# A change to a kernel

A Trainium2 kernel in raw Bass. Each change is traced through the code before it is run; then its result is given, and at the end why.

## The inputs

From the reference program:

~~~python
kernel_name = 'mk_decoder_postln_d1_seqx_r8_4bc967'
~~~

The reference program's inputs, by name, type and shape:

~~~text
x: float32 [32, 64, 512]
ctx_4096: float32 [32, 64, 512]
L0_xattn_Wq: float32 [512, 64]
L0_xattn_Wk: float32 [512, 64]
L0_xattn_Wv: float32 [512, 64]
L0_xattn_Wo: float32 [64, 512]
L0_xattn_bo: float32 [64]
L0_xattn_g: float32 [1, 64, 1]
L0_ffn_w_gate: float32 [1376, 512]
L0_ffn_w_up: float32 [1376, 512]
L0_ffn_w_down: float32 [512, 1376]
~~~

## The kernel

This version passes the check below. Parts that the changes do not touch are left out, as marked.

~~~python
import itertools
import math
from contextlib import ExitStack
import concourse.bass as bass
from concourse import mybir
from concourse.bass import ds
ALU = mybir.AluOpType
ACT = mybir.ActivationFunctionType
F32 = mybir.dt.float32
BF16 = mybir.dt.bfloat16
FP8 = mybir.dt.float8e4
I32 = mybir.dt.int32
X = mybir.AxisListType.X
P = 128
class Chain:
    def __init__(self, eng, sem, wait_alone):
        self.eng, self.sem, self.wait_alone, self.count = eng, sem, wait_alone, 0
        self.before_loop = 0
    def link(self, ins, alone=False):
        self.count = self.count + 1
        ins.then_inc(self.sem, 1)
        if alone:
            self.wait_alone(self.eng, self.sem, self.before_loop + self.count)
        else:
            self.eng.wait_ge(self.sem, self.before_loop + self.count)
    def enter(self, i, per_turn):
        self.before_loop = i * per_turn + self.count
        self.per_turn, self.at_entry, self.count = per_turn, self.count, 0
    def leave(self, turns):
        assert self.count == self.per_turn, (self.count, self.per_turn)
        self.count = self.at_entry + turns * self.per_turn
        self.before_loop = 0
class Semaphores:
    pass
def decoder_kernel(nc, x, ctx_in, Wq, Wk, Wv, Wo, bo, g, w_gate, w_up, w_down, out):
    B, C, L = x.shape
    HID, DIM = Wq.shape
    DH = DIM
    HEADS = HID // DH
    FFN = w_gate.shape[0]
    GRP = 32
    T = B * C // P
    NJ = HID // P
    NT = L // P
    KT = L // P
    FT = (FFN + P - 1) // P
    FR = FFN - (FT - 1) * P
    GX, GH = L // GRP, FFN // GRP
    CH = [(0, 15 * GRP), (15 * GRP, 14 * GRP), (29 * GRP, 14 * GRP)]
    NC = len(CH)
    SCALE = float(DH) ** -0.5
    TINY = 2.0 ** math.floor(math.log2(1e-30))
    LG = L // 4
    CL = 8
    CHUNKS = LG // CL
    with ExitStack() as stack:
        def sb(name, shape, dt=F32):
            return stack.enter_context(nc.sbuf_tensor(name, shape, dt))
        def sem(name):
            return stack.enter_context(nc.semaphore(name))
        bank = [stack.enter_context(nc.psum_tensor(f"bank{i}", [P, 512], F32)) for i in range(8)]
        xt = sb("xt", [P, T, L])
        ident = sb("ident", [P, P])
        ident_bf = sb("ident_bf", [P, P], BF16)
        wg_area = sb("wg_area", [P, KT * FFN // 2])
        wgT = wg_area[:].bitcast(BF16).rearrange("p (k f) -> p k f", k=KT)
        wuT = sb("wuT", [P, KT, FFN], BF16)
        wdT = sb("wdT", [P, FT, L], BF16)
        WqT = sb("WqT", [P, 2, HID])
        WkT = sb("WkT", [P, 2, HID])
        Bs = sb("Bs", [P, NJ, P])
        bo_all = sb("bo_all", [P, C])
        g8 = sb("g8", [P, 1])
        minus_half = sb("minus_half", [P, 4])
        st6 = sb("st6", [P, 6])
        mv = sb("mv", [P, 2])
        carrier = sb("carrier", [1, 16], I32)
        eps_tile = sb("eps_tile", [P, 1])
        vare = sb("vare", [P, 1])
        rstd = sb("rstd", [P, 1])
        AREA = 29264
        big = sb("big", [P, AREA])
        off = 0
        def cut(n):
            nonlocal off
            off += n
            assert off <= AREA
            return big[:, off - n:off]
# ... lines 89 to 104 left out
        wqn = wg_area[:, 0:NJ * 3 * C].rearrange("p (t c) -> p t c", t=NJ)
        wkn = wg_area[:, NJ * 3 * C:NJ * 6 * C].rearrange("p (t c) -> p t c", t=NJ)
        wvn = wg_area[:, NJ * 6 * C:NJ * 7 * C].rearrange("p (t c) -> p t c", t=NJ)
        won = wg_area[0:C, NJ * 7 * C:NJ * 7 * C + HID]
        woT = wg_area[:, NJ * 7 * C + HID:NJ * 8 * C + HID].rearrange("p (t c) -> p t c", t=NJ)
        off = 0
        EK = cut(2 * NJ * L).rearrange("p (b j n) -> p b j n", b=2, j=NJ)
        EQ = cut(2 * NT * HID).rearrange("p (b i h) -> p b i h", b=2, i=NT)
        ET = cut(NT * HID).rearrange("p (i h) -> p i h", i=NT)
        PTs = cut(NJ * L).rearrange("p (j n) -> p j n", j=NJ)
        x1s = cut(L)
        ctxs = big[:, ctx_at:ctx_at + L]
        ctxT = cut(NT * P).rearrange("p (i c) -> p i c", i=NT)
        ATs = cut(HID)
        GTs = cut(NJ * C).rearrange("p (j o) -> p j o", j=NJ)
        Ysb = cut(NT * P).rearrange("p (i o) -> p i o", i=NT)
        Ysq = cut(NT * C).rearrange("p (i o) -> p i o", i=NT)
# ... lines 122 to 145 left out
        shift = cut(1)
        neg_mean = cut(1)
        zero = cut(1)
        s = Semaphores()
        s.consts = sem("consts")
        s.small_loaded = sem("small_loaded")
        s.w_scaled = sem("w_scaled")
        s.w_shifted = sem("w_shifted")
        s.w_clipped = sem("w_clipped")
        s.w_quantized = sem("w_quantized")
        s.w_transposed = sem("w_transposed")
        s.w_copied = sem("w_copied")
        s.proj_transposed = sem("proj_transposed")
        s.proj_copied = sem("proj_copied")
# ... lines 160 to 176 left out
        s.msg_ready = sem("msg_ready")
        s.msg_added = sem("msg_added")
        s.ln_var = sem("ln_var")
        s.ln_shift = sem("ln_shift")
        s.ln_rstd = sem("ln_rstd")
        s.x1_ready = sem("x1_ready")
        s.x1s_ready = sem("x1s_ready")
        s.ctx_loaded = sem("ctx_loaded")
        s.klog_ready = sem("klog_ready")
        s.qlog_ready = sem("qlog_ready")
        s.k_max_ready = sem("k_max_ready")
        s.k_exp_done = sem("k_exp_done")
        s.q_shifted = sem("q_shifted")
        s.q_exp_done = sem("q_exp_done")
        s.q_rec_ready = sem("q_rec_ready")
        s.p_ready = sem("p_ready")
# ... lines 193 to 206 left out
        s.y_normed = sem("y_normed")
# ... lines 208 to 211 left out
        s.x_shifted = sem("x_shifted")
# ... lines 213 to 233 left out
        DN = L // P
        GU = 2 * FT
        ITEMS = DN + GU
        EARLY = 6
        def w_part(h):
            return h // 2 % 2 if isinstance(h, int) and h < EARLY else 1
        def w_cols(h):
            return slice(L * w_part(h), L * w_part(h) + L)
        carriers = itertools.cycle(range(16))
        def wait_alone(dve, semaphore, value):
            dve.wait_ge(semaphore, value)
            if not isinstance(value, int):
                k = next(carriers)
                dve.memset(carrier[:, k:k + 1], 0)
        def x1_index(t):
            return 1 if isinstance(t, int) and t == 0 else 2 * t
        def x2_index(t):
            return 2 * T - 2 if isinstance(t, int) and t == T - 1 else 2 * t + 1
        def groups(a):
            return a.rearrange("p (g k) -> p g k", k=GRP)
        def spread(a, n):
            return a.unsqueeze(2).to_broadcast([a.shape[0], n, GRP])
        block = stack.enter_context(nc.Block())
        @block.sync
        def _(sp):
            sp.dma_start(wqn[:, :, C:2 * C], Wq.rearrange("(t p) c -> p t c", p=P)).then_inc(s.small_loaded, 16)
            sp.dma_start(wkn[:, :, C:2 * C], Wk.rearrange("(t p) c -> p t c", p=P)).then_inc(s.small_loaded, 16)
            sp.dma_start(wvn, Wv.rearrange("(t p) c -> p t c", p=P)).then_inc(s.small_loaded, 16)
            sp.dma_start(won, Wo).then_inc(s.small_loaded, 16)
            sp.dma_start(bo_all[:], bo.rearrange("(a c) -> a c", a=1).to_broadcast([P, C])).then_inc(s.small_loaded, 16)
            for h in range(2):
                sp.dma_start(g8[C * h:C * h + C, :], g.rearrange("a c b -> (a c) b")).then_inc(s.small_loaded, 16)
            def load_down(q):
                sp.dma_start(wst[:, q % 2], w_down[P * q:P * q + P, :]).then_inc(s.w_loaded[q % 2][0], 16)
            def load_gu(h, w, src):
                rows, cols = src.shape
                sp.dma_start(wst[0:rows, w, w_cols(h)], src).then_inc(s.w_loaded[w][w_part(h)], 16)
            for q in range(2):
                load_down(q)
            def load_x64(h):
                sp.dma_start(x64[C * h:C * h + C], x[:, :, L // 2 * h:L // 2 * (h + 1)].rearrange("b c l -> c b l")
                             ).then_inc(s.x_loaded, 16)
            def load_xq(j):
                sp.dma_start(xq[B * j:B * j + B], x[:, :, LG * j:LG * j + LG]).then_inc(s.x_loaded, 16)
            for q in range(2, DN):
                load_x64(q - 2)
                sp.wait_ge(s.w_clipped, q - 1)
                load_down(q)
            for h in range(EARLY + 2):
                if h < 4:
                    load_xq(h)
                    sp.wait_ge(s.w_clipped, DN - 1 + h % 2)
                else:
                    sp.wait_ge(s.w_clipped, DN + h - 3)
                load_gu(h, h % 2, (w_gate, w_up)[h % 2][P * (h // 2):P * (h // 2) + P, :])
            sp.dma_start(xt[:], x_tok).then_inc(s.xt_loaded, 16)
            with sp.Fori(EARLY // 2 + 1, FT - 1) as i:
                for w, src in enumerate((w_gate, w_up)):
                    sp.wait_ge(s.w_clipped, 2 * i + w + DN - 1)
                    load_gu(GU, w, src[ds(i * P, P), :])
            for w, src in enumerate((w_gate, w_up)):
                sp.wait_ge(s.w_clipped, ITEMS - 3 + w)
                load_gu(GU, w, src[(FT - 1) * P:FFN, :])
            sp.dma_start(ctxs, ctx_tok[0]).then_inc(s.ctx_loaded, 16)
            with sp.Fori(1, T) as t:
                sp.wait_ge(s.klog_ready, 8 * t)
                sp.wait_ge(s.ctxT_ready, t)
                sp.dma_start(ctxs, ctx_tok[t]).then_inc(s.ctx_loaded, 16)
            with sp.Fori(0, T) as t:
                sp.wait_ge(s.out_ready, t + 1)
                sp.dma_start(out_tok[t], xo).then_inc(s.out_stored, 16)
            sp.wait_ge(s.out_stored, 16 * T)
        @block.gpsimd
        def _(pool):
            ch = Chain(pool, s.pool_chain, wait_alone)
            ch.link(pool.memset(ident[:], 0.0))
            ch.link(pool.affine_select(out=ident[:], in_=ident[:], compare_op=ALU.not_equal, fill=1.0, base=0,
                                       pattern=[[-1, P]], channel_multiplier=1))
            pool.tensor_copy(ident_bf[:], ident[:]).then_inc(s.consts, 1)
            pool.memset(eps_tile[:], 1e-5).then_inc(s.consts, 1)
            pool.memset(xs_flat, 0.0).then_inc(s.consts, 1)
            pool.memset(pd_flat, 0.0).then_inc(s.consts, 1)
            pool.memset(minus_half[:], -0.5).then_inc(s.consts, 1)
            for w in (wqn, wkn):
                pool.memset(w[:, :, 0:C], 0.0).then_inc(s.consts, 1)
                pool.memset(w[:, :, 2 * C:3 * C], 0.0).then_inc(s.consts, 1)
            pool.wait_ge(s.small_loaded, 16 * 7)
            pool.tensor_scalar(g8[:], g8[:], float(C) ** 0.5, 1.0, ALU.mult, ALU.mult).then_inc(s.g8_ready, 1)
            def shift_w(q, slot, rows, cols):
                pool.wait_ge(s.w_scaled, q + 1)
                gr = (cols.stop - cols.start) // GRP
                src = groups(wst[0:rows, slot, cols])
                pool.tensor_tensor(src, src, spread(q_inv[0:rows, slot, 0:gr], gr),
                                   ALU.mult).then_inc(s.w_shifted, 1)
            def copy_q(c, k, first=False):
                if not first:
                    pool.wait_ge(s.msg_ready, 2 * c - 2)
                pool.tensor_copy(qs[:, k, :, 0].rearrange("p l c -> p c l"), xq[:, :, ds(CL * c, CL)]
                                 ).then_inc(s.qs_ready, 1)
            def norm_scores(c, k):
                pool.wait_ge(s.score_sums_ready, c + 1)
                pool.tensor_tensor(sc[:, k], sc[:, k], s_sum[:, k].unsqueeze(2).to_broadcast([P, CL, B]), ALU.mult
                                   ).then_inc(s.probs_ready, 1)
            for q in range(DN):
                shift_w(q, q % 2, P, slice(0, FFN))
            for h in range(EARLY):
                shift_w(DN + h, h % 2, P, w_cols(h))
            pool.wait_ge(s.x_loaded, 16 * 6)
            for c in range(2):
                copy_q(c, c, True)
# ... lines 344 to 349 left out
            for w in range(2):
                shift_w(ITEMS - 2 + w, w, FR, w_cols(GU))
            def ln_rsqrt(n):
                pool.wait_ge(s.ln_var, n + 1)
                ch.link(pool.tensor_tensor(vare[:], mv[:, 1:2], eps_tile[:], ALU.add))
                pool.tensor_tensor(rstd[:], vare[:], minus_half[:, 0:1], ALU.pow).then_inc(s.ln_rstd, 1)
            def norm_p(b, par):
                pool.wait_ge(s.q_rec_ready, b + 1)
                for i in range(NT):
                    e = EQ[:, par, i].rearrange("p (h d) -> p h d", d=DH)
                    r = qsum[:, par, HEADS * i:HEADS * (i + 1)].unsqueeze(2).to_broadcast([P, HEADS, DH])
                    pool.tensor_tensor(e, e, r, ALU.mult).then_inc(s.p_ready, 1)
            def shift_x(t):
                pool.wait_ge(s.x_scaled, t + 1)
                pool.tensor_tensor(groups(xy), groups(xt[:, t, :]), spread(xk[1], GX), ALU.mult
                                   ).then_inc(s.x_shifted, 1)
            def norm_y(b, par):
                y = Ysb[:, :, C * par:C * par + C]
                pool.wait_ge(s.y_biased, b + 1)
                pool.tensor_tensor(Ysq, y, y, ALU.mult).then_inc(s.y_squared, 1)
                pool.wait_ge(s.y_ss, b + 1)
                ch.link(pool.tensor_tensor(yrn, yss, minus_half[:], ALU.pow))
                pool.tensor_tensor(y, y, yrn.unsqueeze(2).to_broadcast([P, NT, C]), ALU.mult).then_inc(s.y_normed, 1)
            def slot(b, par, t, front=True, y=True):
                ahead = par == 0 and not (isinstance(t, int) and t == T - 1)
                if ahead:
                    ln_rsqrt(x1_index(t))
                if y:
                    norm_y(b - 1, 1 - par)
                if par == 1 and not (isinstance(t, int) and t == 0):
                    shift_x(t - 1)
                if ahead:
                    pool.wait_ge(s.qlog_ready, 8 * t + 8)
                    pool.wait_ge(s.x1_ready, t + 2)
                    pool.tensor_copy(x1s, xt[:, t + 1, :]).then_inc(s.x1s_ready, 1)
                if par == 0 and y:
                    ln_rsqrt(x2_index(t))
                if front:
                    norm_p(b + 1, 1 - par)
            ln_rsqrt(0)
            pool.wait_ge(s.x1_ready, 1)
            pool.tensor_copy(x1s, xt[:, 0, :]).then_inc(s.x1s_ready, 1)
            norm_p(0, 0)
            slot(0, 0, 0, y=False)
            slot(1, 1, 0)
            with pool.Fori(1, T - 1) as t:
                ch.enter(t - 1, 4)
                slot(2 * t, 0, t)
# ... lines 398 to 404 left out
            def ln_shift(t):
                n = 2 * T + t
                pool.wait_ge(s.ln_var, n + 1)
                pool.tensor_tensor(neg_mean, zero, mv[:, 0:1], ALU.subtract)
                ch.link(pool.tensor_tensor(vare[:], mv[:, 1:2], eps_tile[:], ALU.add))
                if not (isinstance(t, int) and t == 0):
                    pool.wait_ge(s.out_ready, t)
                ch.link(pool.tensor_tensor(rstd[:], vare[:], minus_half[:, 0:1], ALU.pow))
                pool.tensor_tensor(shift, neg_mean, rstd[:], ALU.mult).then_inc(s.ln_shift, 1)
            def scale_h(t):
                pool.wait_ge(s.h_inv_ready, t + 1)
                pool.tensor_tensor(groups(hy), groups(hh), spread(hk[1], GH), ALU.mult).then_inc(s.hy_ready, 1)
# ... lines 417 to 428 left out
        def _(dve):
            ch = Chain(dve, s.dve_chain, wait_alone)
            def group_scales(src, amax, inv, scale):
                ch.link(dve.tensor_reduce(amax, groups(src), X, ALU.max, apply_absolute_value=True))
                ch.link(dve.tensor_scalar(amax.bitcast(I32), amax.bitcast(I32), 0x7F800000, None, ALU.bitwise_and))
                ch.link(dve.tensor_scalar(scale, amax, TINY, 2.0 ** -7, ALU.max, ALU.mult))
                return dve.tensor_scalar(inv.bitcast(I32), scale.bitcast(I32), -1.0, float(254 << 23),
                                         ALU.mult, ALU.add)
            def to_fp8(o8, y):
                return dve.tensor_scalar(o8, y, 240.0, -240.0, ALU.min, ALU.max, saturate=False)
            def scale_w(q, slot, rows, cols, loaded):
                gr = (cols.stop - cols.start) // GRP
                dve.wait_ge(s.w_loaded[slot][cols.start // L], loaded)
                group_scales(wst[0:rows, slot, cols],
                             *(a[0:rows, slot, 0:gr] for a in (q_amax, q_inv, q_scale))).then_inc(s.w_scaled, 1)
            def quantize_w(q, slot, rows, cols, first=False):
                n = cols.stop - cols.start
                gr = n // GRP
                wait_alone(dve, s.w_shifted, q + 1)
                to_fp8(w8[0:rows, slot, 0:n], wst[0:rows, slot, cols]).then_inc(s.w_clipped, 1)
                wait_alone(dve, s.w_clipped, q + 1)
                if not first:
                    wait_alone(dve, s.w_transposed, q - 1)
                dve.tensor_tensor(groups(wbf[0:rows, slot, 0:n]), groups(w8[0:rows, slot, 0:n]),
                                  spread(q_scale[0:rows, slot, 0:gr], gr), ALU.mult).then_inc(s.w_quantized, 1)
            def early_loaded(h):
                return (16 * (DN // 2) + 16 * (h // 4 + 1)) if w_part(h) == 0 else 16 * ((h + 2) // 4)
            for q in range(2):
                scale_w(q, q, P, slice(0, FFN), 16)
            for q in range(DN):
                quantize_w(q, q % 2, P, slice(0, FFN), q < 2)
                if q + 2 < DN:
                    scale_w(q + 2, q % 2, P, slice(0, FFN), 32)
                else:
# ... lines 463 to 468 left out
            def shift_scores(c, k):
                dve.wait_ge(s.scores_ready, c + 1)
                scores = bank[k][:, 0:CL * B].rearrange("p (l m) -> p l m", m=B)
                ch.link(dve.tensor_reduce(s_max[:, k], scores, X, ALU.max))
                dve.tensor_tensor(sc[:, k], scores, s_max[:, k].unsqueeze(2).to_broadcast([P, CL, B]),
                                  ALU.subtract).then_inc(s.scores_shifted, 1)
            def probs(c, k):
                dve.wait_ge(s.exp_ready, c + 1)
                ch.link(dve.tensor_reduce(s_sum[:, k], sc[:, k], X, ALU.add))
                dve.reciprocal(s_sum[:, k], s_sum[:, k]).then_inc(s.score_sums_ready, 1)
            def transpose_probs(c, k, first=False):
                dve.wait_ge(s.probs_ready, c + 1)
                if not first:
                    dve.wait_ge(s.pd_ready, c - 1)
                dve.transpose(pT[:, k].rearrange("p l m -> p (l m)"),
                              sc[:, k].rearrange("p l m -> p (l m)")).then_inc(s.pT_ready, 1)
# ... lines 485 to 521 left out
            def ln_stats(src):
                ch.link(dve.bn_stats(st6[:], src), alone=True)
                dve.bn_aggr(mv[:], st6[:]).then_inc(s.ln_var, 1)
            def ln_apply(n, dst, src, stored=0):
                if not isinstance(stored, int) or stored:
                    dve.wait_ge(s.out_stored, stored)
                dve.wait_ge(s.ln_rstd, n + 1)
                return dve.tensor_scalar(dst, src, mv[:, 0:1], rstd[:], ALU.subtract, ALU.mult)
            def layernorm(n, dst, src, stored=0):
                ln_stats(src)
                return ln_apply(n, dst, src, stored)
# ... lines 533 to 544 left out
            def q_sum(b, par, i):
                dve.wait_ge(s.q_exp_done, 4 * b + i + 1)
                ch.link(dve.tensor_reduce(qsum[:, par, HEADS * i:HEADS * (i + 1)],
                                          EQ[:, par, i].rearrange("p (h d) -> p h d", d=DH), X, ALU.add))
            def q_recs(b, par):
                dve.reciprocal(qsum[:, par], qsum[:, par]).then_inc(s.q_rec_ready, 1)
            def bias_y(b, par):
                dve.wait_ge(s.y_ready, b + 1)
                dve.tensor_tensor(Ysb[:, :, C * par:C * par + C],
                                  bank[6][:, 0:NT * C].rearrange("p (i o) -> p i o", o=C),
                                  bo_all[:].unsqueeze(1).to_broadcast([P, NT, C]), ALU.add).then_inc(s.y_biased, 1)
            def sum_y(b):
                dve.wait_ge(s.y_squared, b + 1)
                ch.link(dve.tensor_reduce(yss, Ysq, X, ALU.add))
                dve.tensor_scalar(yss, yss, 1e-24, None, ALU.max).then_inc(s.y_ss, 1)
# ... lines 560 to 569 left out
            def add_y(t):
                dve.wait_ge(s.yT_ready, t + 1)
                dve.scalar_tensor_tensor(out=xt[:, t, :], in0=bank[7][:], scalar=g8[:, 0:1], in1=xt[:, t, :],
                                         op0=ALU.mult, op1=ALU.add).then_inc(s.x2_added, 1)
                wait_alone(dve, s.x2_added, t + 1)
                ln_stats(xt[:, t, :])
            def scale_x(t):
                wait_alone(dve, s.x2_ready, t + 1)
                group_scales(xt[:, t, :], *xk).then_inc(s.x_scaled, 1)
            def quantize_x(t):
                wait_alone(dve, s.x_shifted, t + 1)
                ch.link(to_fp8(x8, xy), alone=True)
                if not (isinstance(t, int) and t == 0):
                    wait_alone(dve, s.xq_ready, t)
                dve.tensor_tensor(groups(xqn), groups(x8), spread(xk[2], GX), ALU.mult).then_inc(s.xqn_ready, 1)
            def slot(b, par, t, front=True, y=True):
                even, ahead = par == 0, par == 0 and not (isinstance(t, int) and t == T - 1)
                f, fp = b + 1, 1 - par
                if front:
                    maxima(f, fp, 0)
                if ahead:
                    ln_stats(xt[:, t + 1, :])
                if front:
                    maxima(f, fp, 1)
                    q_sum(f, fp, 0)
                if ahead:
                    ln_apply(x1_index(t), xt[:, t + 1, :], xt[:, t + 1, :]).then_inc(s.x1_ready, 1)
                if y:
                    bias_y(b - 1, fp)
                if front:
                    q_sum(f, fp, 1)
                if y:
                    sum_y(b - 1)
                quantizes = not even and not (isinstance(t, int) and t == 0)
                if quantizes:
                    scale_x(t - 1)
                if front:
                    maxima(f, fp, 2)
                    q_sum(f, fp, 2)
                if even and y:
                    add_y(t - 1)
                if quantizes:
                    quantize_x(t - 1)
                if front:
                    maxima(f, fp, 3)
                    q_sum(f, fp, 3)
                    q_recs(f, fp)
                if even and y:
                    ln_apply(x2_index(t), xt[:, t - 1, :], xt[:, t - 1, :]).then_inc(s.x2_ready, 1)
                scale_g(b, par)
# ... lines 620 to 651 left out
            def quantize_h(t):
                wait_alone(dve, s.hy_ready, t + 1)
                ch.link(to_fp8(h8, hy), alone=True)
                if not (isinstance(t, int) and t == 0):
                    dve.wait_ge(s.hT_ready, 2 * t)
                wait_alone(dve, s.h_inv_ready, t + 1)
                dve.tensor_tensor(groups(hq), groups(h8), spread(hk[2], GH), ALU.mult).then_inc(s.hq_ready, 1)
            def add_down(t):
                dve.wait_ge(s.down_ready, t + 1)
                if not (isinstance(t, int) and t == 0):
                    wait_alone(dve, s.out_ready, t)
                ch.link(dve.tensor_tensor(yo, xt[:, t, :], bank[7][:], ALU.add), alone=True)
                ln_stats(yo)
# ... lines 665 to 674 left out
            ch.leave(T - 2)
            add_down(T - 1)
        @block.scalar
        def _(act):
            def copy(dst, src):
                return act.activation(dst, src, ACT.Copy)
            for w, dst in enumerate((WqT, WkT)):
                for par in range(2):
                    act.wait_ge(s.proj_transposed, 2 * w + par + 1)
                    copy(dst[:, par], bank[4 + 2 * w + par][:]).then_inc(s.proj_copied, 1)
            act.wait_ge(s.wo_transposed, 1)
            copy(woT, bank[4][:, 0:NJ * C].rearrange("p (t c) -> p t c", t=NJ)).then_inc(s.wo_copied, 1)
            act.wait_ge(s.b_ready, 1)
            for h in range(2):
                act.activation(Bs[:, :, C * h:C * h + C], bank[5 + h][:, 0:NJ * C].rearrange("p (j o) -> p j o", j=NJ),
                               ACT.Copy, scale=SCALE).then_inc(s.b_copied, 1)
            def copy_gu(q, w, rows, r0):
                act.wait_ge(s.w_transposed, q + 1)
                src = bank[2 + w][:].bitcast(BF16)[:, 0:KT * P].rearrange("p (k r) -> p k r", k=KT)
                copy((wgT, wuT)[w][:, :, r0], src[:, :, 0:rows]).then_inc(s.w_copied, 1)
            def copy_down(q, w):
                act.wait_ge(s.w_transposed, q + 1)
                lo = bank[2 * w][:].bitcast(BF16).rearrange("p (f o) -> p f o", o=P)
                hi = bank[2 * w + 1][:].bitcast(BF16).rearrange("p (f o) -> p f o", o=P)
                o0 = slice(P * q, P * q + P)
                copy(wdT[:, 0:8, o0], lo)
                copy(wdT[:, 8:FT - 1, o0], hi[:, 0:FT - 9])
                copy(wdT[0:FR, FT - 1, o0], hi[0:FR, FT - 9]).then_inc(s.w_copied, 1)
            for q in range(DN):
                copy_down(q, q % 2)
            for h in range(EARLY - 1):
                copy_gu(DN + h, h % 2, P, slice(h // 2 * P, h // 2 * P + P))
            act.wait_ge(s.consts, 9)
            act.wait_ge(s.x_loaded, 16 * 6)
            def copy_x(c, k):
                for h in range(2):
                    rows = slice(C * h, C * h + C)
                    src = x64[rows].rearrange("c n (j l) -> c n j l", j=2)[:, :, :, ds(c * CL, CL)]
                    last = copy(xs[rows, k, :, 2 * h:2 * h + 2].rearrange("c l j n -> c n j l"), src)
                last.then_inc(s.xs_ready, 1)
            def copy_q(c, k, first=False):
                if not first:
                    act.wait_ge(s.msg_ready, 2 * c - 2)
                copy(qs[:, k, :, 1].rearrange("p l c -> p c l"), xq[:, :, ds(CL * c, CL)]).then_inc(s.qs_copied, 1)
            def turn(i, copies=True):
                for k in range(2):
                    c = 2 * i + k
                    act.wait_ge(s.scores_shifted, c + 1)
                    act.activation(sc[:, k], sc[:, k], ACT.Exp, scale=float(C) ** -0.5).then_inc(s.exp_ready, 1)
                    if copies:
                        act.wait_ge(s.scores_ready, c + 1)
# ... lines 726 to 744 left out
            def exps(b, par, i):
                act.wait_ge(s.k_max_ready, 4 * b + i + 1)
                if i == 0 and not (isinstance(b, int) and b < 2):
                    act.wait_ge(s.kT_ready, 4 * b - 4)
                    act.wait_ge(s.gt_copied, 2 * b - 2)
                act.activation(EK[:, par, i], bank[i % 2][:], ACT.Exp, bias=kneg[:, par, i:i + 1],
                               accum_out=ksum[:, par, i:i + 1]).then_inc(s.k_exp_done, 1)
                act.wait_ge(s.q_shifted, 4 * b + i + 1)
                act.activation(EQ[:, par, i], EQ[:, par, i], ACT.Exp).then_inc(s.q_exp_done, 1)
            def copy_k(b, i):
                act.wait_ge(s.kT_ready, 4 * b + i + 1)
                if i == 0 and not (isinstance(b, int) and b == 0):
                    act.wait_ge(s.at_ready, b)
                copy(ET[:, i], bank[2 + i % 2][:]).then_inc(s.kT_copied, 1)
            def copy_p(b, j):
                act.wait_ge(s.pqT_ready, 4 * b + j + 1)
                if j == 0 and not (isinstance(b, int) and b == 0):
                    act.wait_ge(s.y_ready, b)
                copy(PTs[:, j], bank[2 + j % 2][:]).then_inc(s.pqT_copied, 1)
            def slot(b, par, t, front=True):
                late = not (isinstance(b, int) and b == 0)
                f, fp = b + 1, 1 - par
                rows = slice(C * par, C * par + C)
                for i in range(2):
                    copy_k(b, i)
                if front:
                    exps(f, fp, 0)
                if par == 0:
                    act.wait_ge(s.ctxT_ready, t + 1)
                    if late:
                        act.wait_ge(s.at_ready, 2 * t)
                    copy(ctxT, bank[7][:].rearrange("p (i c) -> p i c", i=NT)).then_inc(s.ctxT_copied, 1)
                if front:
                    exps(f, fp, 1)
                for i in range(2, 4):
                    copy_k(b, i)
                if front:
                    exps(f, fp, 2)
                for j in range(2):
                    copy_p(b, j)
                act.wait_ge(s.at_ready, b + 1)
                if late:
                    act.wait_ge(s.gt_ready, b)
                copy(ATs[rows], bank[6][rows, :]).then_inc(s.at_copied, 1)
                if front:
                    exps(f, fp, 3)
                for j in range(2, 4):
                    copy_p(b, j)
            def keep_xq(t):
                act.wait_ge(s.xqn_ready, t + 1)
                copy(xqb[:, t], xqn).then_inc(s.xq_ready, 1)
            for i in range(NT):
                exps(0, 0, i)
            slot(0, 0, 0)
            slot(1, 1, 0)
            with act.Fori(1, T - 1) as t:
                slot(2 * t, 0, t)
                slot(2 * t + 1, 1, t)
# ... lines 803 to 807 left out
            def copy_xT(t, k):
                act.wait_ge(s.xqT_ready, t + 1)
                copy(xqT[:, k], bank[0][:].bitcast(BF16)[:, 0:L].rearrange("p (k n) -> p k n", k=KT)
                     ).then_inc(s.xqT_copied, 1)
            def silu(t):
                for c, (c0, w) in enumerate(CH):
                    act.wait_ge(s.gu_ready, NC * t + c + 1)
                    if not (isinstance(t, int) and t == 0):
                        act.wait_ge(s.h_ready, NC * t + c + 1 - NC)
                    act.activation(hs[:, c0:c0 + w], bank[1 + c][:, 0:w], ACT.Silu).then_inc(s.silu_ready, 1)
# ... lines 818 to 826 left out
            def result(t):
                act.wait_ge(s.ln_shift, t + 1)
                if not (isinstance(t, int) and t == 0):
                    act.wait_ge(s.out_stored, 16 * t)
                act.activation(xo, yo, ACT.Identity, bias=shift, scale=rstd[:]).then_inc(s.out_ready, 1)
            def turn(t, first=False, k=0):
                silu(t)
                if not first:
                    copy_h(t - 1)
                if not (isinstance(t, int) and t == T - 1):
                    copy_xT(t + 1, 1 - k)
                if not first:
                    result(t - 1)
# ... lines 840 to 845 left out
            for k in range(2):
                turn(T - 2 + k, k=k)
            copy_h(T - 1)
            result(T - 1)
        @block.tensor
        def _(pe):
            pe.wait_ge(s.consts, 9)
            pe.wait_ge(s.small_loaded, 16 * 7)
            for w, src in enumerate((wqn, wkn)):
                for par in range(2):
                    for j in range(NJ):
                        last = pe.transpose(bank[4 + 2 * w + par][:, P * j:P * j + P],
                                            src[:, j, C - C * par:3 * C - C * par], ident[:])
                    last.then_inc(s.proj_transposed, 1)
            pe.wait_ge(s.proj_copied, 4)
            for j in range(NJ):
                last = pe.transpose(bank[4][:, C * j:C * j + C], won[:, P * j:P * j + P], ident[0:C, 0:C])
            last.then_inc(s.wo_transposed, 1)
            pe.wait_ge(s.wo_copied, 1)
            for h in range(2):
                rows = slice(C * h, C * h + C)
# ... lines 867 to 871 left out
            def transpose_gu(q, w, rows):
                pe.wait_ge(s.w_quantized, q + 1)
                pe.wait_ge(s.w_copied, q - 1)
                o = bank[2 + w][:].bitcast(BF16)
                for k in range(KT):
                    last = pe.transpose(o[:, P * k:P * k + rows], wbf[0:rows, w, P * k:P * k + P],
                                        ident_bf[0:rows, 0:rows])
                last.then_inc(s.w_transposed, 1)
# ... lines 880 to 935 left out
            def logits(b, par, t, i):
                late = i >= 2 or not (isinstance(b, int) and b == 0)
                if i == 0 and par == 0:
                    pe.wait_ge(s.ctx_loaded, 16 * t + 16)
                if late:
                    pe.wait_ge(s.k_exp_done, 4 * b + i - 1)
                pe.matmul(bank[i % 2][:], WkT[:, par, P * i:P * i + P], ctxs, start=True, stop=True
                          ).then_inc(s.klog_ready, 1)
                if i == 0 and par == 0:
                    pe.wait_ge(s.x1s_ready, t + 1)
                if late:
                    pe.wait_ge(s.q_shifted, 4 * b + i - 1)
                pe.matmul(bank[4 + i % 2][:], x1s[:, P * i:P * i + P], WqT[:, par], start=True, stop=True
                          ).then_inc(s.qlog_ready, 1)
            def transpose_k(b, par, i):
                if i == 0:
                    pe.wait_ge(s.k_exp_done, 4 * b + 4)
                if i >= 2:
                    pe.wait_ge(s.kT_copied, 4 * b + i - 1)
                elif not (isinstance(b, int) and b == 0):
                    pe.wait_ge(s.pqT_copied, 4 * b + i - 1)
                for j in range(NJ):
                    last = pe.transpose(bank[2 + i % 2][:, P * j:P * j + P], EK[:, par, j, P * i:P * i + P], ident[:])
                last.then_inc(s.kT_ready, 1)
# ... lines 960 to 969 left out
            def a_product(b, t, i):
                pe.wait_ge(s.kT_copied, 4 * b + i + 1)
                return pe.matmul(bank[6][:], ctxT[:, i], ET[:, i], start=(i == 0), stop=(i == NT - 1))
            def y_product(b):
                pe.wait_ge(s.gt_copied, 2 * b + 2)
                pe.wait_ge(s.pqT_copied, 4 * b + 4)
                for i in range(NT):
                    for j in range(NJ):
                        last = pe.matmul(bank[6][:, C * i:C * i + C], PTs[:, j, P * i:P * i + P], GTs[:, j],
                                         start=(j == 0), stop=(j == NJ - 1))
                last.then_inc(s.y_ready, 1)
            def transpose_y(t):
                pe.wait_ge(s.y_normed, 2 * t + 2)
                for i in range(NT):
                    last = pe.transpose(bank[7][:, P * i:P * i + P], Ysb[:, i], ident[:])
                last.then_inc(s.yT_ready, 1)
            def slot(b, par, t, front=True, y=True):
                f, fp = b + 1, 1 - par
                ft = t if par == 0 else t + 1
                rows = slice(C * par, C * par + C)
                if front:
                    logits(f, fp, ft, 0)
                for i in range(2):
                    transpose_k(b, par, i)
                if par == 0:
                    if y:
                        pe.wait_ge(s.gt_copied, 2 * b)
                    for i in range(NT):
                        last = pe.transpose(bank[7][:, P * i:P * i + P], ctxs[:, P * i:P * i + P], ident[:])
                    last.then_inc(s.ctxT_ready, 1)
                if front:
                    logits(f, fp, ft, 1)
                if y:
                    y_product(b - 1)
                for i in range(2, 4):
                    transpose_k(b, par, i)
                if par == 0:
                    pe.wait_ge(s.ctxT_copied, t + 1)
                if front:
                    logits(f, fp, ft, 2)
                if y:
                    pe.wait_ge(s.y_biased, b)
                for i in range(4):
                    last = a_product(b, t, i)
                last.then_inc(s.at_ready, 1)
                for j in range(2):
                    transpose_p(b, par, j)
                if par == 0 and y:
                    transpose_y(t - 1)
                if front:
                    logits(f, fp, ft, 3)
                for j in range(2, 4):
                    transpose_p(b, par, j)
                pe.wait_ge(s.at_copied, b + 1)
                if par == 0 and y:
                    pe.wait_ge(s.x2_added, t)
                if par == 1:
                    pe.wait_ge(s.gt_copied, 2 * b)
                for j in range(NJ):
                    last = pe.matmul(bank[7][:, P * j:P * j + P], ATs[rows, P * j:P * j + P], Bs[rows, j],
                                     start=True, stop=True)
                last.then_inc(s.gt_ready, 1)
# ... lines 1032 to 1042 left out
            def transpose_x(t):
                pe.wait_ge(s.xq_ready, t + 1)
                if not (isinstance(t, int) and t == 0):
                    pe.wait_ge(s.xqT_copied, t)
                o = bank[0][:].bitcast(BF16)
                for k in range(KT):
                    last = pe.transpose(o[:, P * k:P * k + P], xqb[:, t, P * k:P * k + P], ident_bf[:])
                last.then_inc(s.xqT_ready, 1)
# ... lines 1051 to 1081 left out
            def turn(t, k, first=False):
                gate_up(t, k)
                if not first:
                    transpose_h(t - 1)
                if not (isinstance(t, int) and t == T - 1):
                    transpose_x(t + 1)
                if not first:
                    down(t - 1)
# ... lines 1090 to 1100 left out
_INS = ["x", "ctx_4096", "L0_xattn_Wq", "L0_xattn_Wk", "L0_xattn_Wv", "L0_xattn_Wo", "L0_xattn_bo", "L0_xattn_g",
        "L0_ffn_w_gate", "L0_ffn_w_up", "L0_ffn_w_down"]
def kernel(**inputs):
# ... lines 1104 to 1108 left out
    for name in _INS:
        a = np.ascontiguousarray(inputs[name])
        arrays[f"in_{name}_dram"] = a
        args.append(nc.dram_tensor(f"in_{name}_dram", a.shape, mybir.dt.from_np(a.dtype), kind="ExternalInput").ap())
    out = nc.dram_tensor("out_0_dram", inputs["x"].shape, F32, kind="ExternalOutput").ap()
# ... lines 1114 to 1117 left out
~~~

## The check

Each version is built for the chip and then run in the instruction-level simulator with its race detector on. The run must end, and the outputs must be finite and agree with the reference within bounds. A version can fail by a data race, a semaphore race, a deadlock, NaN or inf, wrong values, a read of memory that it has not written, or a refusal by the build. The simulator fills memory that was never written with NaN and refuses most reads of bytes that still belong to an earlier tile. The race detector takes semaphore waits and drains, with what follows from them, as order. Queue order serves between TensorE's matmuls and transposes, except in the row-tile case below; on another engine it does not order a compute instruction's write after an earlier compute instruction's read, whatever the distance. It also counts as data races, when nothing orders them, two engines on one PSUM bank and 32-partition quadrant, reads included; two matmuls from different row tiles of one tiling mode into one bank and quadrant; and two Pool instructions in which different Q7 cores both read or both write the same 16 partitions, the cores being counted from each operand's start partition. A wait on an engine's compute instruction covers its earlier compute instructions. Most reads of SBUF or PSUM bytes last written under another tensor's name are refused, padding included.

## Change 1, to the kernel above

~~~diff
--- before.py
+++ after.py
@@ -8,9 +8,11 @@
 ACT = mybir.ActivationFunctionType
 F32 = mybir.dt.float32
 BF16 = mybir.dt.bfloat16
+FP16 = mybir.dt.float16
 FP8 = mybir.dt.float8e4
 I32 = mybir.dt.int32
 X = mybir.AxisListType.X
+XY = mybir.AxisListType.XY
 P = 128
 class Chain:
     def __init__(self, eng, sem, wait_alone):
@@ -66,11 +68,15 @@
         wgT = wg_area[:].bitcast(BF16).rearrange("p (k f) -> p k f", k=KT)
         wuT = sb("wuT", [P, KT, FFN], BF16)
         wdT = sb("wdT", [P, FT, L], BF16)
-        WqT = sb("WqT", [P, 2, HID])
+        Wqs = sb("Wqs", [P, HID])
+        Wq2 = sb("Wq2", [P, 2, HID], FP16)
+        q_scales = sb("q_scales", [P, 2])
         WkT = sb("WkT", [P, 2, HID])
         Bs = sb("Bs", [P, NJ, P])
         bo_all = sb("bo_all", [P, C])
         g8 = sb("g8", [P, 1])
+        ones = sb("ones", [1, P])
+        wq_max = sb("wq_max", [P, 2])
         minus_half = sb("minus_half", [P, 4])
         st6 = sb("st6", [P, 6])
         mv = sb("mv", [P, 2])
@@ -112,7 +118,9 @@
         EQ = cut(2 * NT * HID).rearrange("p (b i h) -> p b i h", b=2, i=NT)
         ET = cut(NT * HID).rearrange("p (i h) -> p i h", i=NT)
         PTs = cut(NJ * L).rearrange("p (j n) -> p j n", j=NJ)
-        x1s = cut(L)
+        x1n = cut(L)
+        x1d = cut(2 * L).rearrange("p (b l) -> p b l", b=2)
+        x1p = cut(L).bitcast(FP16).rearrange("p (b l) -> p b l", b=2)
         ctxs = big[:, ctx_at:ctx_at + L]
         ctxT = cut(NT * P).rearrange("p (i c) -> p i c", i=NT)
         ATs = cut(HID)
@@ -149,6 +157,14 @@
         s = Semaphores()
         s.consts = sem("consts")
         s.small_loaded = sem("small_loaded")
+        s.q_max_ready = sem("q_max_ready")
+        s.q_max_transposed = sem("q_max_transposed")
+        s.q_scales_ready = sem("q_scales_ready")
+        s.q_scales_spread = sem("q_scales_spread")
+        s.q_scales_copied = sem("q_scales_copied")
+        s.q_scaled = sem("q_scaled")
+        s.q_high_ready = sem("q_high_ready")
+        s.q_low_ready = sem("q_low_ready")
         s.w_scaled = sem("w_scaled")
         s.w_shifted = sem("w_shifted")
         s.w_clipped = sem("w_clipped")
@@ -180,7 +196,10 @@
         s.ln_shift = sem("ln_shift")
         s.ln_rstd = sem("ln_rstd")
         s.x1_ready = sem("x1_ready")
-        s.x1s_ready = sem("x1s_ready")
+        s.x1n_ready = sem("x1n_ready")
+        s.x1d_loaded = sem("x1d_loaded")
+        s.x1_high_ready = sem("x1_high_ready")
+        s.x1_split = sem("x1_split")
         s.ctx_loaded = sem("ctx_loaded")
         s.klog_ready = sem("klog_ready")
         s.qlog_ready = sem("qlog_ready")
@@ -256,7 +275,8 @@
         block = stack.enter_context(nc.Block())
         @block.sync
         def _(sp):
-            sp.dma_start(wqn[:, :, C:2 * C], Wq.rearrange("(t p) c -> p t c", p=P)).then_inc(s.small_loaded, 16)
+            for h in range(2):
+                sp.dma_start(wqn[:, :, C * h:C * h + C], Wq.rearrange("(t p) c -> p t c", p=P)).then_inc(s.small_loaded, 16)
             sp.dma_start(wkn[:, :, C:2 * C], Wk.rearrange("(t p) c -> p t c", p=P)).then_inc(s.small_loaded, 16)
             sp.dma_start(wvn, Wv.rearrange("(t p) c -> p t c", p=P)).then_inc(s.small_loaded, 16)
             sp.dma_start(won, Wo).then_inc(s.small_loaded, 16)
@@ -294,8 +314,15 @@
             for w, src in enumerate((w_gate, w_up)):
                 sp.wait_ge(s.w_clipped, ITEMS - 3 + w)
                 load_gu(GU, w, src[(FT - 1) * P:FFN, :])
+            def load_x1d(t):
+                sp.wait_ge(s.x1n_ready, t + 1)
+                for b in range(2):
+                    for h in range(2):
+                        sp.dma_start(x1d[C * h:C * h + C, b], x1n[C * b:C * b + C]).then_inc(s.x1d_loaded, 16)
             sp.dma_start(ctxs, ctx_tok[0]).then_inc(s.ctx_loaded, 16)
+            load_x1d(0)
             with sp.Fori(1, T) as t:
+                load_x1d(t)
                 sp.wait_ge(s.klog_ready, 8 * t)
                 sp.wait_ge(s.ctxT_ready, t)
                 sp.dma_start(ctxs, ctx_tok[t]).then_inc(s.ctx_loaded, 16)
@@ -314,10 +341,10 @@
             pool.memset(xs_flat, 0.0).then_inc(s.consts, 1)
             pool.memset(pd_flat, 0.0).then_inc(s.consts, 1)
             pool.memset(minus_half[:], -0.5).then_inc(s.consts, 1)
-            for w in (wqn, wkn):
-                pool.memset(w[:, :, 0:C], 0.0).then_inc(s.consts, 1)
-                pool.memset(w[:, :, 2 * C:3 * C], 0.0).then_inc(s.consts, 1)
-            pool.wait_ge(s.small_loaded, 16 * 7)
+            pool.memset(wkn[:, :, 0:C], 0.0).then_inc(s.consts, 1)
+            pool.memset(wkn[:, :, 2 * C:3 * C], 0.0).then_inc(s.consts, 1)
+            pool.memset(ones[:], 1.0).then_inc(s.consts, 1)
+            pool.wait_ge(s.small_loaded, 16 * 8)
             pool.tensor_scalar(g8[:], g8[:], float(C) ** 0.5, 1.0, ALU.mult, ALU.mult).then_inc(s.g8_ready, 1)
             def shift_w(q, slot, rows, cols):
                 pool.wait_ge(s.w_scaled, q + 1)
@@ -334,6 +361,8 @@
                 pool.wait_ge(s.score_sums_ready, c + 1)
                 pool.tensor_tensor(sc[:, k], sc[:, k], s_sum[:, k].unsqueeze(2).to_broadcast([P, CL, B]), ALU.mult
                                    ).then_inc(s.probs_ready, 1)
+            pool.wait_ge(s.q_high_ready, 1)
+            pool.tensor_tensor(Wq2[:, 1], Wqs[:], Wq2[:, 0], ALU.subtract).then_inc(s.q_low_ready, 1)
             for q in range(DN):
                 shift_w(q, q % 2, P, slice(0, FFN))
             for h in range(EARLY):
@@ -353,6 +382,15 @@
                 pool.wait_ge(s.ln_var, n + 1)
                 ch.link(pool.tensor_tensor(vare[:], mv[:, 1:2], eps_tile[:], ALU.add))
                 pool.tensor_tensor(rstd[:], vare[:], minus_half[:, 0:1], ALU.pow).then_inc(s.ln_rstd, 1)
+            def keep_x1(t):
+                pool.wait_ge(s.x1_ready, t + 1)
+                if not (isinstance(t, int) and t == 0):
+                    pool.wait_ge(s.x1d_loaded, 64 * t)
+                pool.tensor_copy(x1n, xt[:, t, :]).then_inc(s.x1n_ready, 1)
+            def split_x1(b, par):
+                pool.wait_ge(s.x1_high_ready, b + 1)
+                pool.tensor_tensor(x1p[C:P, par], x1d[C:P, par], x1p[C:P, par], ALU.subtract).then_inc(s.x1_split, 1)
+                pool.wait_ge(s.x1_split, b + 1)
             def norm_p(b, par):
                 pool.wait_ge(s.q_rec_ready, b + 1)
                 for i in range(NT):
@@ -379,16 +417,23 @@
                 if par == 1 and not (isinstance(t, int) and t == 0):
                     shift_x(t - 1)
                 if ahead:
-                    pool.wait_ge(s.qlog_ready, 8 * t + 8)
-                    pool.wait_ge(s.x1_ready, t + 2)
-                    pool.tensor_copy(x1s, xt[:, t + 1, :]).then_inc(s.x1s_ready, 1)
+                    keep_x1(t + 1)
+                    pool.wait_ge(s.x1n_ready, t + 2)
+                elif isinstance(t, int) and t == 0:
+                    pool.wait_ge(s.y_normed, b)
+                elif par == 1:
+                    pool.wait_ge(s.x_shifted, t)
+                if not (isinstance(t, int) and t == T - 1):
+                    split_x1(b + 2, par)
                 if par == 0 and y:
                     ln_rsqrt(x2_index(t))
                 if front:
                     norm_p(b + 1, 1 - par)
             ln_rsqrt(0)
-            pool.wait_ge(s.x1_ready, 1)
-            pool.tensor_copy(x1s, xt[:, 0, :]).then_inc(s.x1s_ready, 1)
+            keep_x1(0)
+            pool.wait_ge(s.x1n_ready, 1)
+            for b in range(2):
+                split_x1(b, b)
             norm_p(0, 0)
             slot(0, 0, 0, y=False)
             slot(1, 1, 0)
@@ -453,6 +498,18 @@
                                   spread(q_scale[0:rows, slot, 0:gr], gr), ALU.mult).then_inc(s.w_quantized, 1)
             def early_loaded(h):
                 return (16 * (DN // 2) + 16 * (h // 4 + 1)) if w_part(h) == 0 else 16 * ((h + 2) // 4)
+            dve.wait_ge(s.small_loaded, 16 * 8)
+            dve.tensor_reduce(wq_max[:, 0:1], wqn[:, :, 0:C], XY, ALU.max,
+                              apply_absolute_value=True).then_inc(s.q_max_ready, 1)
+            dve.wait_ge(s.q_max_transposed, 1)
+            top, pair = wq_max[0:1, 1:2], q_scales[0:1, :]
+            ch.link(dve.tensor_reduce(top, bank[7][0:1, 0:P], X, ALU.max))
+            ch.link(dve.tensor_scalar(top.bitcast(I32), top.bitcast(I32), 0x7F800000, None, ALU.bitwise_and))
+            ch.link(dve.tensor_scalar(pair[:, 1:2], top, TINY, 2.0 ** -14, ALU.max, ALU.mult))
+            dve.tensor_scalar(pair[:, 0:1].bitcast(I32), pair[:, 1:2].bitcast(I32), -1.0, float(254 << 23),
+                              ALU.mult, ALU.add).then_inc(s.q_scales_ready, 1)
+            dve.wait_ge(s.q_scales_spread, 1)
+            dve.tensor_copy(q_scales[:], bank[7][:, P:P + 2]).then_inc(s.q_scales_copied, 1)
             for q in range(2):
                 scale_w(q, q, P, slice(0, FFN), 16)
             for q in range(DN):
@@ -678,10 +735,14 @@
         def _(act):
             def copy(dst, src):
                 return act.activation(dst, src, ACT.Copy)
-            for w, dst in enumerate((WqT, WkT)):
-                for par in range(2):
-                    act.wait_ge(s.proj_transposed, 2 * w + par + 1)
-                    copy(dst[:, par], bank[4 + 2 * w + par][:]).then_inc(s.proj_copied, 1)
+            act.wait_ge(s.proj_transposed, 1)
+            act.wait_ge(s.q_scales_copied, 1)
+            act.activation(Wqs[:], bank[4][:], ACT.Identity, scale=q_scales[:, 0:1]).then_inc(s.q_scaled, 1)
+            act.wait_ge(s.q_scaled, 1)
+            copy(Wq2[:, 0], Wqs[:]).then_inc(s.q_high_ready, 1)
+            for par in range(2):
+                act.wait_ge(s.proj_transposed, par + 2)
+                copy(WkT[:, par], bank[5 + par][:]).then_inc(s.proj_copied, 1)
             act.wait_ge(s.wo_transposed, 1)
             copy(woT, bank[4][:, 0:NJ * C].rearrange("p (t c) -> p t c", t=NJ)).then_inc(s.wo_copied, 1)
             act.wait_ge(s.b_ready, 1)
@@ -704,7 +765,7 @@
                 copy_down(q, q % 2)
             for h in range(EARLY - 1):
                 copy_gu(DN + h, h % 2, P, slice(h // 2 * P, h // 2 * P + P))
-            act.wait_ge(s.consts, 9)
+            act.wait_ge(s.consts, 8)
             act.wait_ge(s.x_loaded, 16 * 6)
             def copy_x(c, k):
                 for h in range(2):
@@ -750,7 +811,13 @@
                 act.activation(EK[:, par, i], bank[i % 2][:], ACT.Exp, bias=kneg[:, par, i:i + 1],
                                accum_out=ksum[:, par, i:i + 1]).then_inc(s.k_exp_done, 1)
                 act.wait_ge(s.q_shifted, 4 * b + i + 1)
-                act.activation(EQ[:, par, i], EQ[:, par, i], ACT.Exp).then_inc(s.q_exp_done, 1)
+                act.activation(EQ[:, par, i], EQ[:, par, i], ACT.Exp, scale=q_scales[:, 1:2]
+                               ).then_inc(s.q_exp_done, 1)
+            def high_x1(b, par):
+                act.wait_ge(s.x1d_loaded, 64 * (b // 2 + 1) if isinstance(b, int) else 32 * (b - par) + 64)
+                if not (isinstance(b, int) and b < 2):
+                    act.wait_ge(s.qlog_ready, 4 * b - 4)
+                copy(x1p[:, par], x1d[:, par]).then_inc(s.x1_high_ready, 1)
             def copy_k(b, i):
                 act.wait_ge(s.kT_ready, 4 * b + i + 1)
                 if i == 0 and not (isinstance(b, int) and b == 0):
@@ -786,6 +853,8 @@
                 if late:
                     act.wait_ge(s.gt_ready, b)
                 copy(ATs[rows], bank[6][rows, :]).then_inc(s.at_copied, 1)
+                if not (isinstance(t, int) and t == T - 1):
+                    high_x1(b + 2, par)
                 if front:
                     exps(f, fp, 3)
                 for j in range(2, 4):
@@ -793,6 +862,8 @@
             def keep_xq(t):
                 act.wait_ge(s.xqn_ready, t + 1)
                 copy(xqb[:, t], xqn).then_inc(s.xq_ready, 1)
+            for b in range(2):
+                high_x1(b, b)
             for i in range(NT):
                 exps(0, 0, i)
             slot(0, 0, 0)
@@ -849,15 +920,23 @@
             result(T - 1)
         @block.tensor
         def _(pe):
-            pe.wait_ge(s.consts, 9)
-            pe.wait_ge(s.small_loaded, 16 * 7)
-            for w, src in enumerate((wqn, wkn)):
-                for par in range(2):
-                    for j in range(NJ):
-                        last = pe.transpose(bank[4 + 2 * w + par][:, P * j:P * j + P],
-                                            src[:, j, C - C * par:3 * C - C * par], ident[:])
-                    last.then_inc(s.proj_transposed, 1)
-            pe.wait_ge(s.proj_copied, 4)
+            pe.wait_ge(s.consts, 8)
+            pe.wait_ge(s.small_loaded, 16 * 8)
+            for j in range(NJ):
+                last = pe.transpose(bank[4][:, P * j:P * j + P], wqn[:, j, 0:2 * C], ident[:])
+            last.then_inc(s.proj_transposed, 1)
+            for par in range(2):
+                for j in range(NJ):
+                    last = pe.transpose(bank[5 + par][:, P * j:P * j + P], wkn[:, j, C - C * par:3 * C - C * par],
+                                        ident[:])
+                last.then_inc(s.proj_transposed, 1)
+            pe.wait_ge(s.q_max_ready, 1)
+            pe.transpose(bank[7][0:1, 0:P], wq_max[:, 0:1], ident[:]).then_inc(s.q_max_transposed, 1)
+            pe.wait_ge(s.q_scales_ready, 1)
+            pe.matmul(bank[7][:, P:P + 2], ones[:], q_scales[0:1, :], start=True, stop=True
+                      ).then_inc(s.q_scales_spread, 1)
+            pe.wait_ge(s.q_scaled, 1)
+            pe.wait_ge(s.proj_copied, 2)
             for j in range(NJ):
                 last = pe.transpose(bank[4][:, C * j:C * j + C], won[:, P * j:P * j + P], ident[0:C, 0:C])
             last.then_inc(s.wo_transposed, 1)
@@ -941,12 +1020,14 @@
                     pe.wait_ge(s.k_exp_done, 4 * b + i - 1)
                 pe.matmul(bank[i % 2][:], WkT[:, par, P * i:P * i + P], ctxs, start=True, stop=True
                           ).then_inc(s.klog_ready, 1)
-                if i == 0 and par == 0:
-                    pe.wait_ge(s.x1s_ready, t + 1)
+                if i == 0:
+                    pe.wait_ge(s.x1_split, b + 1)
                 if late:
                     pe.wait_ge(s.q_shifted, 4 * b + i - 1)
-                pe.matmul(bank[4 + i % 2][:], x1s[:, P * i:P * i + P], WqT[:, par], start=True, stop=True
-                          ).then_inc(s.qlog_ready, 1)
+                for part in range(2):
+                    last = pe.matmul(bank[4 + i % 2][:], x1p[:, par, P * i:P * i + P], Wq2[:, part],
+                                     start=(part == 0), stop=(part == 1))
+                last.then_inc(s.qlog_ready, 1)
             def transpose_k(b, par, i):
                 if i == 0:
                     pe.wait_ge(s.k_exp_done, 4 * b + 4)
~~~

### Trace

1. The hunks in order.
 - FP16 and XY are new names.
 - WqT [P,2,HID] F32 is replaced by Wqs F32 [P,HID], Wq2 FP16 [P,2,HID] and q_scales [P,2]; ones [1,P] and wq_max [P,2] are new.
 - x1s is replaced by x1n (L), x1d (2L) and x1p (L words viewed as FP16 [2,L]) in `big`.
 - Twelve new semaphores appear; x1s_ready goes.
 - SP loads Wq twice, into columns 0:C and C:2C of wqn, and adds load_x1d.
 - Pool drops the wqn memsets, adds a ones memset, raises small_loaded to 16*8, and adds the Wq2 low part, keep_x1 and split_x1.
 - DVE adds the max, scale and copy chain through bank 7.
 - ACT adds Wqs, Wq2 high, the Exp scale and high_x1.
 - PE changes the projection transposes, the scale broadcast and the qlog matmuls.

2. Counts. consts: ident_bf, eps, xs, pd, minus_half make 5; the two wkn memsets make 7; ones makes 8. Before it was 5+4=9. Both printed waits become 8. small_loaded: Wq twice, Wk, Wv, Wo, bo, g twice = 8 DMAs, so 128. The previous total was 7. Left-out setup lines could hold another wait of either semaphore, which cannot be read.

3. Dimensions. HID fills a 512 bank by four transposes, so HID=512 and NJ=4; C=64 from `C * h` over two halves of P; DIM equals C from the Wq layout; L=512 from the x1 slices and bank-width matmuls. T=B*C/128, with each tile holding two batches. The qlog output has the 128 rows of one L block and 512 columns.

4. What the new product computes. Each wqn row is duplicated, so transposing [P,0:2C] gives bank 4 with WqT on partitions 0:64 and again on 64:128. Wqs is that times the power-of-two inverse; Wq2[:,0] is its fp16 value and Wq2[:,1] the residual. x1d[:,b] holds batch b's x1 rows twice. high_x1 writes fp16(x) to all 128 partitions; split_x1 replaces 64:128 by x − high. Contracting over 128 rows gives xh·W + xl·W for each part, so both parts together give x·W. It is exact to about 22 bits. Shapes agree: stationary [128,128] fp16, moving [128,512] fp16, fp32 out.

5. Scale range. top is masked to a power of two 2^e, multiplied by 2^-14, so scale is 2^(e-14) and inv its reciprocal. The scaled maximum is below 2^15, under fp16's 65504. The inverse trick is bits −scale + (254<<23), the form in group_scales. x1 is layer-normed, so fp16 holds it. Logits are scaled by inv, and Exp uses scale q_scales[:,1:2]. q_shifted (left-out part of maxima) subtracts the maximum; Exp of scaled difference equals the original exponential. Does anything in maxima depend on unscaled q? Those lines are left out; which element is the maximum is invariant to a positive factor.

6. DVE start. `dve.wait_ge(s.small_loaded, 128)` covers wqn. The reduce over XY of [P,NJ,C] gives one column. PE waits q_max_ready and writes bank 7 row 0, 0:128. The transpose takes [128,1] to [1,128]; its identity is fp32 [128,128], legal. DVE reads bank 7 row 0 after q_max_transposed. `top` is written by reduce with ch.link, and each next step is linked. The last, pair[0:1,0:1], increments q_scales_ready.

7. Broadcast. PE: ones [1,128] stationary, q_scales[0:1,:] [1,2] moving, K=1, output bank 7 columns 128:130 over all partitions. Does this collide with DVE's read of bank 7? DVE finished that read before q_scales_ready. Are the two PE writes from different row tiles? The transpose has K=128 and the matmul K=1, and they are separated by PE waiting on a DVE result that itself waited on the transpose, so they are ordered. DVE's `tensor_copy(q_scales[:], ...)` overwrites row 0 after q_scales_spread, so PE's read is complete. ones is written before consts 8. The fp32 broadcast must be exact: products of a power of two and 1.0 are.

8. Chain counts. DVE's chain gains three links outside any loop, before later enter() calls; enter adds self.count to before_loop, so the values stay right. The dropped Pool copies were not links, and keep_x1 and split_x1 are not links either, so `ch.enter(t - 1, 4)` still matches: ln_rsqrt twice and norm_y twice.

9. ACT and PE start. ACT waits proj_transposed 1 and q_scales_copied 1; reads bank 4; waits q_scaled; writes Wq2[:,0]. Then WkT from banks 5 and 6 with proj_transposed 2 and 3. PE then waits q_scaled and proj_copied 2 before reusing bank 4. Other waits on proj_copied are not printed. Later bank 5 and 6 uses follow proj_copied 2. Bank 7's later writers are PE's too; copy_down uses banks 0 to 3. DVE's q_scales copy precedes Wqs by q_scales_copied, which PE's q_scaled wait covers. Cycle check: DVE needs PE's early transposes, PE needs DVE's small_loaded, ACT needs both; no cycle.

10. Is wqn's space still safe? wqn lies in wg_area, reused for wgT. The last readers are PE's transposes and the DVE reduce; copy_gu writes wgT on ACT after q_scaled, which follows the DVE chain. The reduce signalled q_max_ready, then DVE copied, so ACT's q_scales_copied wait covers it. Columns 2C:3C of wqn are never written and never read now.

11. Pool subtraction: `Wq2[:, 1], Wqs[:], Wq2[:, 0]` after q_high_ready, all SBUF. Who waits q_low_ready? No printed line does. PE's qlog reads Wq2[:,1] after x1_split ≥ 1, and that split is a Pool instruction much later, whose wait on an engine's instruction covers earlier ones. So it is ordered.

12. x1 first trips. Pool: ln_rsqrt(0), keep_x1(0) increments x1n_ready to 1; SP load_x1d(0) issues four DMAs, 64. ACT high_x1(0,0) and (1,1) wait 64*(0//2+1)=64; x1_high_ready 1, 2. Pool splits; x1_split 1, 2. PE logits(0) waits 1.
 x1n's, x1d's and x1p's bytes overlay the earlier phase's buffers in `big`, whose readers finish before LN. But x1d and x1p are written by SP and ACT, and ACT's high_x1 at b=0 follows x1d_loaded, which follows x1n_ready and x1_ready. DVE's ln_apply follows add_msg, whose lines are left out.

13. Steady trip. Slot (b=2,par 0,t=1): ACT calls high_x1(4,0): x1d_loaded ≥ 32*4+64=192 = 64*3, tile 2. qlog_ready ≥ 12 means batches 0 to 2 done, so x1p[:,0] is free. In slot 3: b=5, par 1: 32*4+64=192, qlog ≥ 16, batch 3. SP load_x1d(t) waits x1n_ready t+1, then overwrites x1d.14. For that overwrite to be safe, high_x1 and split_x1 of batches 2t−2 and 2t−1 must be done. Pool runs split_x1(2t−2) and split_x1(2t−1) in the two slots before keep_x1(t), each followed by `pool.wait_ge(s.x1_split, b + 1)`. Each split waits for ACT's high. So x1n_ready t+1 implies x1d is free. x1n itself is protected by `pool.wait_ge(s.x1d_loaded, 64 * t)`.

15. Removing `qlog_ready, 8 * t + 8` from Pool: it guarded the single x1s. high_x1's wait on 4b−4 now guards each x1p half, and PE's signal sits on the second matmul of the pair.

16. Deadlock question at b=2, t=1. Pool's split_x1(4) waits ACT, which is past at_ready 3. PE reaches at_ready needing x1_split 4 (batch 3, split in the previous slot) and y_biased 2, neither of which needs Pool's later ln_rsqrt(x2) or norm_p. DVE's x2 apply waits for Pool later, after add_y. SP's load_x1d(2) follows the ctx load for t=1, issued from slot 0 events. Nothing is circular. At t=T−1 the guards drop keep, split and high on both engines.

17. Pool core mapping. split_x1 starts at partition 64 while neighbours start at 0, so its cores are counted differently. Each route in is fenced: x1n_ready t+2, y_normed 1 in slot 1, or x_shifted t for odd t>0; x1_split is waited after. The Trainium skill's GPSIMD page says consecutive Pool instructions are no barrier between cores, and these semaphore waits supply one.

18. Space. Projection buffers: 4096 bytes out, 2048+2048 in, plus about 530. `big` keeps its size; cuts grow by 1536 words, and the printed ones reach about 16400 of 29264. The left-out cuts and ctx_at decide whether ctxs overlaps; this is unknown.

19. Nothing printed fails. The riskiest new access is split_x1's half-partition write of x1p against ACT, PE and Pool's own neighbours; x1_high_ready, high_x1's qlog_ready wait and the two Pool fences close it. What remains is hidden layout and hidden waits. The forecast is a pass.

Verdict before the run: it passes the check (chance of passing: 81 in 100).

### Result

The version passed the check.

## Why change 1 passed

A near version failed with a data race:

~~~text
RaceCondition: Serialization hazard (Pool instruction with Q7 core 0 reading SBUF partitions 64-79 then Pool instruction with Q7 core 4 reading SBUF partitions 64-79): the earlier instruction is Pool instruction #80 and engine Pool is only synchronized with Pool instructions through #79 when the current instruction issues; two Q7 cores both reading, or both writing, the same 16 SBUF partitions at the same time can corrupt data and hang the Pool engine (seen on trn2 hardware). Make the Pool engine wait for the earlier instruction's completion before it issues the current one.
Earlier instruction:
[cut]
~~~

From that version to this one:

~~~diff
--- before.py
+++ after.py
@@ -391,4 +391,5 @@
                 pool.wait_ge(s.x1_high_ready, b + 1)
                 pool.tensor_tensor(x1p[C:P, par], x1d[C:P, par], x1p[C:P, par], ALU.subtract).then_inc(s.x1_split, 1)
+                pool.wait_ge(s.x1_split, b + 1)
             def norm_p(b, par):
                 pool.wait_ge(s.q_rec_ready, b + 1)
@@ -418,4 +419,9 @@
                 if ahead:
                     keep_x1(t + 1)
+                    pool.wait_ge(s.x1n_ready, t + 2)
+                elif isinstance(t, int) and t == 0:
+                    pool.wait_ge(s.y_normed, b)
+                elif par == 1:
+                    pool.wait_ge(s.x_shifted, t)
                 if not (isinstance(t, int) and t == T - 1):
                     split_x1(b + 2, par)
@@ -426,4 +432,5 @@
             ln_rsqrt(0)
             keep_x1(0)
+            pool.wait_ge(s.x1n_ready, 1)
             for b in range(2):
                 split_x1(b, b)
~~~

The riskiest place is `split_x1`. Its operands `x1p[C:P, par]` and `x1d[C:P, par]` start at partition 64, so core 0 serves 64-79. Its full-width Pool neighbours start at 0, so there core 4 serves 64-79. The message states the rule: two cores both reading the same 16 partitions need Pool to wait for the earlier instruction first.

The near version lacked `pool.wait_ge(s.x1_split, b + 1)` after the split. Its message has core 0 first and core 4 second, so a split is the earlier instruction, #80. The pair is likely the prelude's `split_x1(1, 1)` and the first multiply of `norm_p(0, 0)`. `norm_p` waits `q_rec_ready` 1, which comes through batch 0's logits; PE issues those after `x1_split` 1. That covers only the first split, which fits "through #79". The added wait makes Pool see each split finish before anything follows.

The way in is also ordered: `x1n_ready` follows `keep_x1`, `y_normed` is waited in slot 1, and `x_shifted` on later `par == 1` slots. After `keep_x1`, order already runs through `x1n_ready`, SP's `x1d_loaded` and `x1_high_ready`. Dropping the way-in waits alone is not run.

On a chip. No chip run of this version is shown, and a pass in the simulator leaves that open.

The trace in hindsight. The forecast was right. Step 17 decided it: it saw the differing start partitions and named the wait after each split, though it did not follow the prelude's exit into `norm_p(0, 0)`, where the near version likely broke. These two details are false. Step 9 says "PE needs DVE's small_loaded", but SP's loads raise `small_loaded`; what PE needs from DVE is `q_max_ready` and `q_scales_ready`, and the finding of no cycle still holds. Step 17 says "x_shifted t for odd t>0"; the branch `elif par == 1` takes every such slot with t above 0, even t included. Its list of routes also omits the prelude's `pool.wait_ge(s.x1n_ready, 1)`. Steps 2, 5, 12, 16 and 18 leaned on left-out lines (setup waits, `maxima`, `add_msg`, `ctx_at`). In the simulator the pass settles those doubts: no missing wait, overlap or deadlock was met.

To carry over. When a Pool instruction on a partition slice such as `C:P` is added among full-width Pool instructions, check for a completion wait on both sides of it, and check that a wait arriving through other engines covers the last slice instruction rather than only the first.
